# A change to a kernel

A Trainium2 kernel in raw Bass. Each change is traced through the code before it is run; then its result is given, and at the end why.

## The inputs

From the reference program:

~~~python
kernel_name = 'mk_adaln_d1_jaxref_r4_683526'
_drawn_inputs = setup_inputs
def setup_inputs(seed: int=0):
    np.random.seed(seed)
    _w = jnp.asarray
    def _L0_attn_setup():
        import jax, jax.numpy as jnp
        import numpy as np
        import math
        B, T, E = (1, 512, 256)
        H = 16
        D = E // H
        L = 64
        key = jax.random.key(seed)
        ks = jax.random.split(key, 7)
        s = lambda fan: 1.0 / math.sqrt(fan)
        return {'hidden_states': jax.random.normal(ks[0], (B, T, E), dtype=jnp.float32), 'Wq': jax.random.normal(ks[1], (E, E), dtype=jnp.float32) * s(E), 'Wk_down': jax.random.normal(ks[2], (L, E), dtype=jnp.float32) * s(E), 'Wv_down': jax.random.normal(ks[3], (L, E), dtype=jnp.float32) * s(E), 'q_to_latent': jax.random.normal(ks[4], (H, D, L), dtype=jnp.float32) * s(D), 'v_up': jax.random.normal(ks[5], (H, L, D), dtype=jnp.float32) * s(L), 'Wout': jax.random.normal(ks[6], (E, E), dtype=jnp.float32) * s(E)}
    _L0_attn_in = _L0_attn_setup()
    def _L0_ffn_setup():
        import jax, jax.numpy as jnp
        import numpy as np
        import math
        E = 16
        TOP_K = 2
        D = 256
        F = 1024
        SH = 512
        key = jax.random.key(seed)
        ks = jax.random.split(key, 10)
        s = lambda k, shape, fan: jax.random.normal(k, shape, jnp.float32) / np.sqrt(fan)
        return {'x': jax.random.normal(ks[0], (32, 64, D), jnp.float32), 'gate_w': s(ks[1], (E, D), D), 'up_w': s(ks[2], (E, F, D), D), 'up_b': s(ks[3], (E, F), D), 'gw': s(ks[4], (E, F, D), D), 'gb': s(ks[5], (E, F), D), 'down_w': s(ks[6], (E, D, F), F), 'down_b': s(ks[7], (E, D), F), 'sh_gate_w': s(ks[8], (SH, D), D), 'sh_up_w': s(ks[9], (SH, D), D), 'sh_down_w': s(jax.random.fold_in(key, 11), (D, SH), SH)}
    _L0_ffn_in = _L0_ffn_setup()
    _L0_c = _w((lambda *s: np.random.randn(*s).astype(np.float32) * 0.05)(8, 256))
    _L0_wmod = _w((lambda *s: np.random.randn(*s).astype(np.float32) * 0.05)(256, 6 * 256) * 256 ** (-0.5))
    _d = {'L0_attn_hidden_states': _L0_attn_in['hidden_states'], 'L0_attn_Wq': _L0_attn_in['Wq'], 'L0_attn_Wk_down': _L0_attn_in['Wk_down'], 'L0_attn_Wv_down': _L0_attn_in['Wv_down'], 'L0_attn_q_to_latent': _L0_attn_in['q_to_latent'], 'L0_attn_v_up': _L0_attn_in['v_up'], 'L0_attn_Wout': _L0_attn_in['Wout'], 'L0_ffn_gate_w': _L0_ffn_in['gate_w'], 'L0_ffn_up_w': _L0_ffn_in['up_w'], 'L0_ffn_up_b': _L0_ffn_in['up_b'], 'L0_ffn_gw': _L0_ffn_in['gw'], 'L0_ffn_gb': _L0_ffn_in['gb'], 'L0_ffn_down_w': _L0_ffn_in['down_w'], 'L0_ffn_down_b': _L0_ffn_in['down_b'], 'L0_ffn_sh_gate_w': _L0_ffn_in['sh_gate_w'], 'L0_ffn_sh_up_w': _L0_ffn_in['sh_up_w'], 'L0_ffn_sh_down_w': _L0_ffn_in['sh_down_w'], 'L0_c': _L0_c, 'L0_wmod': _L0_wmod}
    _x0 = _d['L0_attn_hidden_states']
    _d['L0_attn_hidden_states'] = jax.random.normal(jax.random.fold_in(jax.random.key(seed), 1), (8, 512, 256), dtype=_x0.dtype)
    del _x0
    return _d
def setup_inputs(seed=0):
    import zlib
    import numpy as np
    out = dict(_drawn_inputs(seed))
    spreads = {}
    factors = {'L0_ffn_up_b': 5.241, 'L0_ffn_gb': 5.091, 'L0_ffn_down_b': 6.25}
    for name, (base, spread) in spreads.items():
        noise = np.random.default_rng([zlib.crc32(name.encode()), seed]).standard_normal(out[name].shape)
        drawn = base * np.exp(spread * noise) if base else spread * noise
        out[name] = jnp.asarray(drawn.astype(out[name].dtype))
    for name, factor in factors.items():
        out[name] = (out[name] * factor).astype(out[name].dtype)
    return out
~~~

## The kernel

This version passes the check below. Parts that the changes do not touch are left out, as marked.

~~~python
from contextlib import ExitStack
import concourse.bass as bass
from concourse import mybir
ALU = mybir.AluOpType
ACT = mybir.ActivationFunctionType
F32 = mybir.dt.float32
F32R = mybir.dt.float32r
BF16 = mybir.dt.bfloat16
I32 = mybir.dt.int32
U32 = mybir.dt.uint32
NB = 8
T = 512
D = 256
NH = 16
DH = 16
NU = 16
NE = 16
# ... lines 18 to 22 left out
ROW = D + NE + D
SPAN = {0: (0, 512), 1: (512, 384), 3: (896, 128), 2: (1024, 256)}
MSPAN = {3: (0, 512), 2: (512, 384), 0: (896, 128), 1: (1024, 256)}
class Lane:
    def __init__(self, sem):
        self.sem, self.n, self.ops, self.seen = sem, 0, [], {}
    def wait(self, *marks):
        for m in marks:
            if m is None:
                continue
            sem, v = m
            if self.seen.get(sem.name, 0) < v:
                self.seen[sem.name] = v
                self.ops.append((None, sem, v))
    def do(self, f):
        self.n += 1
        self.ops.append((f, self.sem, 1))
        return (self.sem, self.n)
    def quiet(self, f):
        self.ops.append((f, None, 0))
    def dma(self, c, f):
        c.n += 16
        self.ops.append((f, c.sem, 16))
        return (c.sem, c.n)
    def last(self):
        return (self.sem, self.n)
# ... lines 49 to 59 left out
def block_program(nc, x, wq, wkd, wvd, q2l, vup, wo, gate, uw, ub, gw, gb, dw, db, sg, su, sd, ct, wmod,
                  cst, cpos, out):
    ctx = ExitStack()
    with ctx:
        def sem(name):
            return ctx.enter_context(nc.semaphore(name))
        def sb_in(stack, name, shape, dt=F32):
            return stack.enter_context(nc.sbuf_tensor(name, shape, dt))
        def dram(name, shape, dt=F32):
            return nc.dram_tensor(name, shape, dt).ap()
        PE, DVE, AC, PL, SP = (Lane(sem(n)) for n in ("s_pe", "s_dve", "s_act", "s_pool", "s_sp"))
        def count(name):
            return Count(sem(name))
        LB = ctx.enter_context(nc.psum_tensor("LB", [128, 1536], F32))
        MB = ctx.enter_context(nc.psum_tensor("MB", [128, 1536], F32))
        UB = ctx.enter_context(nc.psum_tensor("UB", [128, 512], F32))
        XB = ctx.enter_context(nc.psum_tensor("XB", [128, 512], F32))
        modD = dram("modD", [NB, 6, D])
        sdD = dram("sdD", [NU, 2, 128, 2, 512])
        udD = dram("udD", [NU, 2, 128, 512])
        rdD = dram("rdD", [NU, 8, 512])
        hD = dram("hD", [NB, 128, 2, 2, 512])
        xD = dram("xD", [NB, 128, 4, D])
        tab = dram("tab", [NB * T, ROW])
        tabv = tab.rearrange("(b k p) r -> b p k r", k=4, p=128)
        outv = out.rearrange("b (k p) d -> b p k d", p=128)
        out2 = out.rearrange("b t d -> (b t) d")
        xv = x.rearrange("b (k p) d -> b p k d", p=128)
        C = sb_in(ctx, "C", [128, 512])
        ident, Gm, Lm, iotaf = C[:, 0:128], C[:, 128:256], C[:, 256:384], C[:, 384:512]
        LG = sb_in(ctx, "LG", [128, 512])
        ubT = sb_in(ctx, "ubT", [128, NE, 8])
        gbT = sb_in(ctx, "gbT", [128, NE, 8])
# ... lines 93 to 118 stand in the diff
        grr = sb_in(pro, "grr", [128, 96])
        modS = sb_in(pro, "modS", [NB, 6 * D])
        modA = sb_in(pro, "modA", [NB, 2, D])
        modB = sb_in(pro, "modB", [NB, 2, D])
        WM = sb_in(pro, "WM", [128, 2, 3 * 512])
# ... lines 124 to 148 stand in the diff
        c_nm = [count(f"c_nm{i}") for i in range(2)]
        c_u = [count(f"c_u{i}") for i in range(2)]
        c_ur = [count(f"c_ur{i}") for i in range(2)]
        c_bt = [count(f"c_bt{i}") for i in range(2)]
        c_gt = count("c_gt")
        c_d8 = [count(f"c_d8{i}") for i in range(2)]
        c_rd = [count(f"c_rd{i}") for i in range(2)]
        c_h2, c_hd, c_xd = count("c_h2"), count("c_hd"), count("c_xd")
        raw = {"wq": wqr[:], "wo": wor[:]}
        kd, vd, q2, vu = (kdr[:, i, :] for i in range(4))
# ... lines 159 to 190 stand in the diff
        m = DVE.do(lambda e: e.tensor_scalar(sT, sT, 1.0, None, ALU.add))
        DVE.wait(m)
        m = DVE.do(lambda e: e.reciprocal(sT, sT))
# ... lines 194 to 259 stand in the diff
                f = (lambda e, i=i, c=c, a=a, b=b: e.matmul(ps, a(c), b(c), start=(i == 0), stop=(i == 5)))
                if i < 5:
                    PE.quiet(f)
                else:
                    m = PE.do(f)
            return m
        def stats(b, blocks, stt, mvt):
            for k in blocks:
                m = DVE.do(lambda e, k=k: e.bn_stats(stt[:, k, :], X[:, b % 4, k, :]))
            return m
        def moments(stt, mvt, rst, nmt, after, free):
            DVE.wait(after, free)
            for k in range(4):
                m = DVE.do(lambda e, k=k: e.bn_aggr(mvt[:, k, :], stt[:, k, :]))
# ... lines 274 to 280 stand in the diff
        def stats1(b):
            DVE.wait(m_xl[b], s.get("rs1"))
            s["s1", b] = stats(b, range(4), st, mv)
        def moments1(b):
            s["m1", b] = s["rs1"] = moments(st, mv, rs, nm1, s["s1", b], s.get(("xh", b - 1)))
        def scale1(b, half):
            AC.wait(s["m1", b], s.get(("hTp", b - 1)), m_xl[b])
            for k in (2 * half, 2 * half + 1):
# ... lines 289 to 325 stand in the diff
                for r, part in enumerate((0, 1, 0) if kind == 0 else (0, 0, 1)):
# ... lines 327 to 345 stand in the diff
            base = 64 * (u % 2)
            PE.wait(s["stack", u, k // 4])
            for bank, blocks in ((0, (3,)), (1, (2, 0)), (2, (1,))):
                PE.wait(mfree[bank])
                for i in blocks:
                    o, w = MSPAN[i]
                    m = PE.do(lambda e, i=i, o=o, w=w: e.matmul(MB[:, o:o + w], QS[base:base + 48, k, i * 128:(i + 1) * 128],
                                                               KS[base:base + 48, k, 0:w], start=True, stop=True))
                DVE.wait(m, s.get(("nmT", u - 1, k // 4)))
                for i in blocks:
                    o, w = MSPAN[i]
                    DVE.wait(s.get(("junk", i)))
                    mfree[bank] = s["junk", i] = DVE.do(lambda e, i=i, o=o, w=w: e.tensor_tensor_reduce(
                        junk[:, o:o + w], MB[:, o:o + w], MK[:, 512 - w:512], 1.0, -3e38, ALU.add, ALU.max,
                        NM[:, k // 4, 4 * (k % 4) + i:4 * (k % 4) + i + 1]))
            s["nm", u, k] = mfree[2]
            if k % 4 == 3:
# ... lines 363 to 374 stand in the diff
                m = SP.dma(c_nm[half], lambda e, r=r, src=src: e.dma_start(
                    QS[base + r:base + r + 1, 4 * half:4 * half + 4, :].rearrange("p h (i t) -> p (h i) t", t=128).bitcast(F32),
                    src[half][:].bitcast(F32)))
            s["nmd", u, half] = m
        def main(u, k):
            base = 64 * (u % 2)
            n = (8 * u + k)
            slot = n % NP
            PE.wait(s["stack", u, k // 4], s["nmd", u, k // 4])
            for bank, blocks in ((0, (0,)), (1, (1, 3)), (2, (2,))):
                PE.wait(lfree[bank])
                for j in blocks:
                    o, w = SPAN[j]
                    m = PE.do(lambda e, j=j, o=o, w=w: e.matmul(LB[:, o:o + w], KS[base:base + 50, k, j * 128:(j + 1) * 128],
# ... lines 389 to 391 left out
            s["main", u, k] = m
            AC.wait(m0, s.get(("pvn", n - NP)))
            lfree[0] = m1 = AC.do(lambda e: e.activation(P[slot][:, 0:512], LB[:, 0:512], ACT.Exp))
            AC.wait(m)
            m2 = AC.do(lambda e: e.activation(P[slot][:, 512:1280], LB[:, 512:1280], ACT.Exp))
            lfree[1] = lfree[2] = m2
            PL.wait(m2)
            d1 = P[slot][:, 0:1024].rearrange("p (a t) -> p a t", a=2)[:, :, 0:128]
            d2 = P[slot][:, 896:1152].rearrange("p (a t) -> p a t", a=2)
            for dd in (d1, d2):
                m = PL.do(lambda e, dd=dd: e.affine_select(out=dd, in_=dd, compare_op=ALU.is_ge, fill=0.0, base=0,
                                                          pattern=[[0, 2], [1, 128]], channel_multiplier=-1))
            s["P", n] = m
        def pv(u, g):
            b, c = u // 2, u % 2
            PE.wait(s["V", b, 0], s["V", b, 1], ufree[0])
            for h in range(4):
                PE.wait(s["P", 8 * u + 4 * g + h])
            for j in range(4):
                o, w = SPAN[j]
                for h in range(4):
                    slot = (8 * u + 4 * g + h) % NP
                    hd = 8 * c + 4 * g + h
                    m = PE.do(lambda e, j=j, o=o, w=w, h=h, slot=slot, hd=hd: e.matmul(
                        UB[32 * h:32 * h + 32, 128 * j:512], V[b % 2][:, j, hd, :], P[slot][:, o:o + w],
# ... lines 417 to 419 left out
            s["pv", u, g] = m
            AC.wait(m, s.get(("uw", u - 1, g)))
            m = ufree[0] = AC.do(lambda e: e.activation(Us[g][:], UB[:], ACT.Copy))
            SP.wait(m)
            s["uw", u, g] = SP.dma(c_u[g], lambda e: e.dma_start(udD[u, g], Us[g][:]))
        def denominators(u):
            SP.wait(s["uw", u, 0], s["uw", u, 1], s.get(("rdw", u - 2)))
            for g in range(2):
                src = udD[u, g].rearrange("(h r) (c t) -> h r c t", r=32, t=32)[:, DH, :, :]
                m = SP.dma(c_d8[u % 2], lambda e, g=g, src=src: e.dma_start(D8[u % 2][64 * g:64 * g + 64, :], src))
            s["d8", u] = m
        def inverses(u):
            DVE.wait(s["d8", u])
            m = DVE.do(lambda e: e.reciprocal(D8[u % 2][:], D8[u % 2][:]))
            SP.wait(m)
            s["rdw", u] = SP.dma(c_rd[u % 2], lambda e: e.dma_start(rdD[u].rearrange("h (c t) -> (h c) t", t=32), D8[u % 2][:]))
        def gather_heads(u):
            SP.wait(s["rdw", u], s.get(("norm", u - 2)))
            for g in range(2):
                src = udD[u, g].rearrange("(h r) t -> h r t", r=32)
                SP.dma(c_ur[u % 2], lambda e, g=g, src=src: e.dma_start(HT[u % 2][64 * g:64 * g + 64, :], src[:, 0:DH, :]))
            s["ur", u] = SP.dma(c_ur[u % 2], lambda e: e.dma_start(
                DN[u % 2][:], rdD[u].unsqueeze(1).broadcast_to([8, DH, 512])))
        def normalise(u):
            b, c = u // 2, u % 2
            PL.wait(s["ur", u], s.get(("hn", u - 1)))
            s["norm", u] = PL.do(lambda e: e.tensor_tensor(nf[:], HT[u % 2][:], DN[u % 2][:], ALU.mult))
        def split_heads(u):
            b, c = u // 2, u % 2
            m = s["norm", u]
            AC.wait(m, s.get(("out", b - 1, 1)))
# ... lines 451 to 466 stand in the diff
            m = s["x2p"] = s["x2", b, i] = PL.do(lambda e: e.tensor_tensor(xs, xs, tf[:], ALU.add))
        def stats2(b, i):
            DVE.wait(s["x2", b, i], s.get("rs2"))
            s["s2", b] = stats(b, (2 * i, 2 * i + 1), st2, mv2)
            if i == 1:
                SP.wait(s["x2", b, 0], s["x2", b, 1])
                s["xd", b] = SP.dma(c_xd, lambda e: e.dma_start(xD[b], X[:, b % 4, :, :]))
        def moments2(b):
            s["rs2"] = moments(st2, mv2, rs2, nm2, s["s2", b], s.get("th"))
        def scale2(b, half):
            AC.wait(s["rs2"], s.get(("h2", b - 1)))
            for k in (2 * half, 2 * half + 1):
                m = AC.do(lambda e, k=k: e.activation(th[:, k, :], X[:, b % 4, k, :], ACT.Identity, bias=nm2[:, k:k + 1],
                                                      scale=rs2[:, k:k + 1]))
            s["th"] = s["th", b, half] = m
        def shift2(b, half):
            ks = slice(2 * half, 2 * half + 2)
            PL.wait(s["th", b, half], s.get(("h2T", b - 1, 1)), s.get(("tabw", b - 1)), m_bt[b])
            m = PL.do(lambda e: e.tensor_tensor(th[:, ks, :], th[:, ks, :], BT[b % 2][:, 1:2, :].broadcast_to([128, 2, D]), ALU.mult))
            PL.wait(m)
            m = PL.do(lambda e: e.tensor_tensor(H2[:, ks, :], th[:, ks, :], BT[b % 2][:, 2:3, :].broadcast_to([128, 2, D]), ALU.add))
            s["h2", b] = m
            if half == 1:
                SP.wait(m)
# ... lines 491 to 546 stand in the diff
                    scale2(b - 2, 1)
                    if b + 2 < NB:
                        SP.wait(s["th", b - 2, 1])
                        load_x(b + 2, s["xd", b - 2])
                if old2 and k in (0, 2):
                    shift2(b - 2, k // 2)
            else:
# ... lines 554 to 562 stand in the diff
                    scores(b - 2)
                if old and k == 6:
                    moments2(b - 1)
                if old and k == 7:
# ... lines 567 to 572 stand in the diff
                if u + 1 < NU:
                    maxima(u + 1, k)
                if k == 4 and u < NU:
# ... lines 576 to 590 stand in the diff
            return sb_in(ctx, name, shape, dt)
        WG = [[sb(f"WG{i}{p}", [128, 2, F], F32R) for p in "hl"] for i in range(2)]
        WU = [[sb(f"WU{i}{p}", [128, 2, F], F32R) for p in "hl"] for i in range(2)]
        WD = [sb(f"WD{p}", [128, 8, D], F32R) for p in "hl"]
        WR = [sb(f"WR{i}", [128, 2048]) for i in range(2)]
        SIL = [sb(f"SIL{i}", [128, 512]) for i in range(2)]
        HF = [sb(f"HF{i}", [128, 512]) for i in range(2)]
        HTh, HTl = sb("HTh", [128, 8, 512], F32R), sb("HTl", [128, 8, 512], F32R)
        XT = [sb(f"XT{i}", [128, 2, 2, 512], F32R) for i in range(2)]
        EO = sb("EO", [128, 4, D])
        tb = [sb(f"tb{i}", [128, D]) for i in range(2)]
        DB = [sb(f"DB{i}", [128, D]) for i in range(2)]
# ... lines 603 to 608 left out
        XL = sb_in(B, "XL", [128, 4, D])
        GBt = [sb_in(B, f"GBt{i}", [128, D]) for i in range(2)]
        S = sb_in(B, "S", [128, 512])
# ... lines 612 to 619 left out
        XG = [sb(f"XG{i}", [128, 4, ROW]) for i in range(2)]
        c_wr = [count(f"c_wr{i}") for i in range(2)]
        c_xt = [count(f"c_xt{i}") for i in range(2)]
        c_xl, c_st, c_out, c_cp = count("c_xl"), count("c_st"), count("c_out"), count("c_cp")
        c_gb = [count(f"c_gb{i}") for i in range(2)]
        c_db = [count(f"c_db{i}") for i in range(2)]
        c_xg = [count(f"c_xg{i}") for i in range(2)]
        c_sc = count("c_sc")
        for lane in (PE, DVE, AC, PL, SP):
# ... lines 629 to 633 left out
        def piece(dst, src, k, n):
# ... lines 635 to 637 left out
            m = SP.dma(c_wr[i], lambda e: e.dma_start(WR[i][:, 0:k * n].rearrange("p (k n) -> p k n", k=k), src))
# ... lines 639 to 647 left out
            def cut(j):
                ks, cs = cuts[j]
                def f(free=None):
                    AC.wait(m, free)
                    mh = AC.do(lambda e: e.activation(dst[0][:, ks, cs], rv[:, ks, cs], ACT.Copy))
                    DVE.wait(m, mh, free)
                    ml = DVE.do(lambda e: e.tensor_tensor(dst[1][:, ks, cs], rv[:, ks, cs], dst[0][:, ks, cs].bitcast(F32),
                                                          ALU.subtract))
# ... lines 656 to 663 left out
        def glu(m, i, wg, wu, xt, ready, bg, bu, slot, hfree, mid):
            ps = (LB, MB)[i]
            PE.wait(ready, setfree[i][0])
            cs = slice(128 * m, 128 * m + 128)
            mg = terms3(ps[:, 0:512], lambda k: wg[0][:, k, cs], lambda k: wg[1][:, k, cs],
# ... lines 669 to 671 left out
            mu = terms3(ps[:, 512:1024], lambda k: wu[0][:, k, cs], lambda k: wu[1][:, k, cs],
                        lambda k: xt[:, 0, k, :], lambda k: xt[:, 1, k, :])
            AC.wait(mg, s.get(("hf", i)))
            ms = setfree[i][0] = AC.do(lambda e: e.activation(SIL[i][:], ps[:, 0:512], ACT.Silu, bias=bg))
            flush()
            DVE.wait(mu, ms, s.get(("ht", i)))
            mf = setfree[i][1] = s["hf", i] = DVE.do(lambda e: e.scalar_tensor_tensor(
                out=HF[i][:], in0=ps[:, 512:1024], scalar=bu, in1=SIL[i][:], op0=ALU.add, op1=ALU.mult))
            def split():
                AC.wait(mf, hfree)
                mh = AC.do(lambda e: e.activation(HTh[:, slot, :], HF[i][:], ACT.Copy))
                PL.wait(mf, mh, hfree)
# ... lines 684 to 687 left out
        def down(q, slots, last):
            ps = (LB, MB)[q % 2][:, 1024:1280]
# ... lines 690 to 707 left out
        def score_v():
            AC.wait(*ends)
# ... lines 710 to 721 left out
        def spread_v():
            DVE.wait(c["ST"])
            m = c["PT"] = DVE.do(lambda e: e.tensor_copy(PT[:], UB[:]))
            SP.wait(m)
            for k in range(4):
                dst = tab.rearrange("(b k p) r -> k p b r", k=4, p=128)[k, :, :, D:D + NE]
# ... lines 728 to 731 left out
        def bit(n):
            def v():
                if n < 29:
                    DVE.wait(c["mm"])
# ... lines 736 to 764 left out
        def tie_v():
            DVE.wait(c["mm"])
# ... lines 767 to 779 left out
        def pos_v():
# ... lines 781 to 783 left out
            DVE.wait(c["mm"])
# ... lines 785 to 793 left out
        def val_v():
            mt = c["tk"]
            DVE.wait(c["mm"])
# ... lines 797 to 816 left out
        def index(e_):
# ... lines 818 to 833 left out
            PL.wait(m, c["stored"], s.get(("eo", e_ - 2)))
# ... lines 835 to 839 left out
        def turn(e_, ck):
# ... lines 841 to 843 left out
            AC.wait(m, s.get(("glu", e_ - 2)))
            m1 = AC.do(lambda e: e.activation(XT[e_ % 2][:, 0, ck, :], XB[:], ACT.Copy))
            DVE.wait(m, m1)
# ... lines 847 to 850 left out
        for dst, src, k, n in (([w[:, :, 0:SH] for w in WG[1]], sg, 2, SH), ([w[:, :, 0:SH] for w in WU[1]], su, 2, SH),
                               ([w[:, 0:4, :] for w in WD], sd, 4, D)):
# ... lines 853 to 871 left out
        for b in range(NB):
# ... lines 873 to 895 left out
            for q in range(4):
                ps, m = down(q, [4 * (b % 2) + j for j in range(4)], None)
# ... lines 898 to 916 left out
        PL.wait(c["V4"], c["stored"], s["outb", NB - 1])
# ... lines 918 to 930 left out
        for e_ in range(NE):
# ... lines 932 to 958 left out
            PL.wait(scat[0])
            for q in range(4):
                ps, m = down(q, list(range(8)), None)
# ... lines 962 to 970 left out
                PL.wait(m)
# ... lines 972 to 982 left out
        PL.wait(scat[0])
# ... lines 984 to 999 left out
def constants():
    import numpy as np
    p = np.arange(128)
    cst = np.zeros((128, 512), np.float32)
# ... lines 1004 to 1013 left out
def kernel(**inputs):
# ... lines 1015 to 1021 left out
    cst, cpos = constants()
# ... lines 1023 to 1054 left out
~~~

## The check

Each version is built for the chip and then run in the instruction-level simulator with its race detector on. The run must end, and the outputs must be finite and agree with the reference within bounds. A version can fail by a data race, a semaphore race, a deadlock, NaN or inf, wrong values, a read of memory that it has not written, or a refusal by the build. The simulator fills memory that was never written with NaN and refuses most reads of bytes that still belong to an earlier tile.

## Change 1, to the kernel above

~~~diff
--- before.py
+++ after.py
@@ -93,26 +93,46 @@
         A = ExitStack()
         def sa(name, shape, dt=F32):
             return sb_in(A, name, shape, dt)
+        W = {"wo": (sa("woh", [128, 2, 256], F32R), sa("wol", [128, 2, 256], F32R))}
+        GPh, GPl = sa("GPh", [128, 2, 240], F32R), sa("GPl", [128, 2, 240], F32R)
+        X = sa("X", [128, 4, 4, D])
+        HT = [sa(f"HT{i}", [128, 512]) for i in range(2)]
+        DN = [sa(f"DN{i}", [128, 512]) for i in range(2)]
+        D8 = [sa(f"D8{i}", [128, 32]) for i in range(2)]
+        nf = sa("nf", [128, 512])
+        HNh = sa("HNh", [128, 2, 512], F32R)
+        HNl = sa("HNl", [128, 2, 512], F32R)
+        BT = [sa(f"BT{i}", [128, 3, D]) for i in range(2)]
+        tf = sa("tf", [128, 2, D])
+        th = sa("th", [128, 4, D])
+        H2 = sa("H2", [128, 4, D])
+        h2 = sa("h2", [128, 2, 2, 512], F32R)
+        halfc = sa("halfc", [128, 4])
+        st2 = sa("st2", [128, 4, 6])
+        mv2 = sa("mv2", [128, 4, 2])
+        rs2 = sa("rs2", [128, 4])
+        nm2 = sa("nm2", [128, 4])
+        for n in ("wq", "wk", "wv"):
+            W[n] = (sa(n + "h", [128, 2, 256], F32R), sa(n + "l", [128, 2, 256], F32R))
         MK = sa("MK", [128, 512])
-        W = {n: (sa(n + "h", [128, 2, 256], F32R), sa(n + "l", [128, 2, 256], F32R)) for n in ("wq", "wk", "wv", "wo")}
-        GPh, GPl = sa("GPh", [128, 2, 240], F32R), sa("GPl", [128, 2, 240], F32R)
         modT = sa("modT", [128, 2, 2, NB])
         QS = sa("QS", [128, 8, 512], F32R)
         KS = sa("KS", [128, 8, 512], F32R)
-        X = sa("X", [128, 4, 4, D])
         xh = sa("xh", [128, 4, D])
         st = sa("st", [128, 4, 6])
         mv = sa("mv", [128, 4, 2])
         rs = sa("rs", [128, 4])
-        halfc = sa("halfc", [128, 4])
         nm1 = sa("nm1", [128, 4])
-        nm2 = sa("nm2", [128, 4])
-        D8 = [sa(f"D8{i}", [128, 32]) for i in range(2)]
         hf = sa("hf", [128, 2, 512])
         hh = sa("hh", [128, 2, 512], F32R)
         hl = sa("hl", [128, 2, 512], F32R)
         ST = [sa(f"ST{i}", [128, 2, 512], F32R) for i in range(4)]
         V = [sa(f"V{i}", [128, 4, NH, 32]) for i in range(2)]
+        NM = sa("NM", [128, 2, 16])
+        NMh = [sa(f"NMh{i}", [16, 128], F32R) for i in range(2)]
+        NMl = [sa(f"NMl{i}", [16, 128], F32R) for i in range(2)]
+        junk = sa("junk", [128, 1280], BF16)
+        Us = [sa(f"Us{i}", [128, 512]) for i in range(2)]
         pro = ExitStack()
         wqr, wor = sb_in(pro, "wqr", [128, 512]), sb_in(pro, "wor", [128, 512])
         kdr = sb_in(pro, "kdr", [64, 4, 256])
@@ -124,25 +144,8 @@
         pro.close()
         NP = 6
         P = [sa(f"P{i}", [128, 1280]) for i in range(NP)]
-        NM = sa("NM", [128, 2, 16])
-        NMh = [sa(f"NMh{i}", [16, 128], F32R) for i in range(2)]
-        NMl = [sa(f"NMl{i}", [16, 128], F32R) for i in range(2)]
-        junk = sa("junk", [128, 1280], BF16)
-        Us = [sa(f"Us{i}", [128, 512]) for i in range(2)]
-        HT = [sa(f"HT{i}", [128, 512]) for i in range(2)]
-        DN = [sa(f"DN{i}", [128, 512]) for i in range(2)]
-        nf = sa("nf", [128, 512])
-        HNh = sa("HNh", [128, 2, 512], F32R)
-        HNl = sa("HNl", [128, 2, 512], F32R)
-        BT = [sa(f"BT{i}", [128, 3, D]) for i in range(2)]
-        tf = sa("tf", [128, 2, D])
-        th = sa("th", [128, 4, D])
-        st2 = sa("st2", [128, 4, 6])
-        mv2 = sa("mv2", [128, 4, 2])
-        rs2 = sa("rs2", [128, 4])
-        H2 = sa("H2", [128, 4, D])
-        h2 = sa("h2", [128, 2, 2, 512], F32R)
         c_in, c_mod, c_mr = count("c_in"), count("c_mod"), count("c_mr")
+        c_in0, c_in1, c_in2 = count("c_in0"), count("c_in1"), count("c_in2")
         c_x = [count(f"c_x{i}") for i in range(4)]
         c_w = [count(f"c_w{i}") for i in range(4)]
         c_q = [count(f"c_q{i}") for i in range(4)]
@@ -159,32 +162,42 @@
         gr = grr[:, 0:32]
         cT = grr[:, 32:48]
         sT = grr[:, 64:80]
-        m_c = SP.dma(c_mod, lambda e: e.dma_start(cT.rearrange("p (k b) -> p k b", k=2), ct.rearrange("(k p) b -> p k b", p=128)))
-        m_wm = SP.dma(c_mod, lambda e: e.dma_start(WM[:], wmod.rearrange("(k p) n -> p k n", p=128)))
-        SP.dma(c_in, lambda e: e.dma_start(C[:], cst))
-        m_xl = {}
+        m_xl, m_bt = {}, {}
         def load_x(b, free=None):
             SP.wait(free)
             m_xl[b] = SP.dma(c_x[b % 4], lambda e: e.dma_start(X[:, b % 4, :, :], xv[b]))
+        def load_bt(b, free=None):
+            SP.wait(free, m_modD)
+            for i, r in enumerate((2, 4, 3)):
+                m_bt[b] = SP.dma(c_bt[b % 2], lambda e, i=i, r=r: e.dma_start(
+                    BT[b % 2][:, i, :], modD[b, r:r + 1, :].broadcast_to([128, D])))
+            SP.dma(c_gt, lambda e: e.dma_start(tab[b * T:(b + 1) * T, D + NE:ROW], modD[b, 5:6, :].broadcast_to([T, D])))
+        wmv = wmod.rearrange("(k p) n -> p k n", p=128)
         load_x(0)
+        SP.dma(c_in0, lambda e: e.dma_start(cT.rearrange("p (k b) -> p k b", k=2), ct.rearrange("(k p) b -> p k b", p=128)))
+        m_wm = SP.dma(c_in0, lambda e: e.dma_start(WM[:, :, 0:512], wmv[:, :, 0:512]))
+        m_cst = SP.dma(c_in1, lambda e: e.dma_start(C[:], cst))
+        for dst, src in ((kd, wkd), (vd, wvd), (q2, q2l), (vu, vup)):
+            m_kv = SP.dma(c_in2, lambda e, dst=dst, src=src: e.dma_start(dst, src))
         for n, src in (("wq", wq), ("wo", wo)):
             SP.dma(c_in, lambda e, n=n, src=src: e.dma_start(raw[n].rearrange("p (k n) -> p k n", k=2), src.rearrange("(k p) n -> p k n", p=128)))
-        for dst, src in ((kd, wkd), (vd, wvd), (q2, q2l), (vu, vup)):
-            SP.dma(c_in, lambda e, dst=dst, src=src: e.dma_start(dst, src))
         SP.dma(c_in, lambda e: e.dma_start(gr.rearrange("p (k n) -> p k n", k=2), gate.rearrange("(k p) n -> p k n", p=128)))
         SP.dma(c_in, lambda e: e.dma_start(MK[:], cpos[:, 0:512]))
         SP.dma(c_in, lambda e: e.dma_start(ubT[:].rearrange("p e m -> p (e m)"), ub))
         m_in = SP.dma(c_in, lambda e: e.dma_start(gbT[:].rearrange("p e m -> p (e m)"), gb))
-        for b in range(1, 4):
+        load_x(1)
+        m_wm2 = SP.dma(c_mod, lambda e: e.dma_start(WM[:, :, 512:], wmv[:, :, 512:]))
+        for b in range(2, 4):
             load_x(b)
-        DVE.do(lambda e: e.memset(GPh[:].bitcast(F32), 0.0))
-        DVE.do(lambda e: e.memset(GPl[:].bitcast(F32), 0.0))
-        DVE.do(lambda e: e.memset(halfc[:], -0.5))
-        DVE.do(lambda e: e.memset(LG[:], 0.0))
+        m_half = PL.do(lambda e: e.memset(halfc[:], -0.5))
+        PL.do(lambda e: e.memset(KS[32:64, :, :].bitcast(F32), 1.0))
+        m_ks = PL.do(lambda e: e.memset(KS[96:128, :, :].bitcast(F32), 1.0))
         for i in range(2):
-            DVE.do(lambda e, i=i: e.memset(V[i][:], 1.0))
-        DVE.do(lambda e: e.memset(KS[32:64, :, :].bitcast(F32), 1.0))
-        m_ms = DVE.do(lambda e: e.memset(KS[96:128, :, :].bitcast(F32), 1.0))
+            m_vs = PL.do(lambda e, i=i: e.memset(V[i][:], 1.0))
+        PL.do(lambda e: e.memset(GPh[:].bitcast(F32), 0.0))
+        PL.do(lambda e: e.memset(GPl[:].bitcast(F32), 0.0))
+        m_gp = PL.do(lambda e: e.memset(LG[:], 0.0))
+        s = {}
         AC.wait(m_wm)
         m = AC.do(lambda e: e.activation(sT, cT, ACT.Exp, scale=-1.0))
         DVE.wait(m)
@@ -194,66 +207,59 @@
         DVE.wait(m)
         m_sT = DVE.do(lambda e: e.tensor_tensor(sT, sT, cT, ALU.mult))
         PE.wait(m_sT, m_wm)
-        for g in range(3):
-            for k in range(2):
-                m = PE.do(lambda e, g=g, k=k: e.matmul(LB[0:NB, g * 512:(g + 1) * 512], sT[:, 8 * k:8 * k + 8],
-                                                      WM[:, k, g * 512:(g + 1) * 512], start=(k == 0), stop=(k == 1)))
-        m_modp = m
         for c4 in range(4):
             for k in range(2):
                 m = PE.do(lambda e, c4=c4, k=k: e.matmul(UB[:, c4 * 8:c4 * 8 + 8], WM[:, k, c4 * 128:(c4 + 1) * 128],
                                                         sT[:, 8 * k:8 * k + 8], start=(k == 0), stop=(k == 1)))
-        DVE.wait(m, m_modp)
-        m = DVE.do(lambda e: e.tensor_copy(modT[:].rearrange("p a c b -> p (a c b)"), UB[:, 0:32]))
-        m_modT0 = m
-        DVE.wait(m)
-        m_modT = DVE.do(lambda e: e.tensor_scalar(modT[:, 1, :, :], modT[:, 1, :, :], 1.0, None, ALU.add))
-        m = DVE.do(lambda e: e.tensor_copy(modS[:], LB[0:NB, :]))
-        DVE.wait(m)
-        gates = modS[:].rearrange("p (a r d) -> p a r d", a=2, r=3)[:, :, 2, :]
-        m1 = DVE.do(lambda e: e.scalar_tensor_tensor(out=modA[:], in0=gates, scalar=-1.0, in1=gates, op0=ALU.mult, op1=ALU.max))
-        DVE.wait(m1)
-        DVE.do(lambda e: e.tensor_scalar(modA[:], modA[:], 0.25, None, ALU.max))
-        m2 = DVE.do(lambda e: e.tensor_scalar(modB[:], gates, 0.0, 2.0, ALU.is_ge, ALU.mult))
-        DVE.wait(m2)
-        m2 = DVE.do(lambda e: e.tensor_scalar(modB[:], modB[:], -1.0, None, ALU.add))
-        DVE.wait(m2)
-        DVE.do(lambda e: e.tensor_tensor(gates, modA[:], modB[:], ALU.mult))
-        m = DVE.do(lambda e: e.tensor_scalar(modS[:, 4 * D:5 * D], modS[:, 4 * D:5 * D], 1.0, None, ALU.add))
-        SP.wait(m)
-        m_modD = SP.dma(c_mr, lambda e: e.dma_start(modD.rearrange("b r d -> b (r d)"), modS[:]))
-        m_bt = {}
-        def load_bt(b, free=None):
-            SP.wait(free, m_modD)
-            for i, r in enumerate((2, 4, 3)):
-                m_bt[b] = SP.dma(c_bt[b % 2], lambda e, i=i, r=r: e.dma_start(
-                    BT[b % 2][:, i, :], modD[b, r:r + 1, :].broadcast_to([128, D])))
-            SP.dma(c_gt, lambda e: e.dma_start(tab[b * T:(b + 1) * T, D + NE:ROW], modD[b, 5:6, :].broadcast_to([T, D])))
-        load_bt(0)
-        load_bt(1)
-        PE.wait(m_in)
-        PE.wait(m)
+        m_modp = m
+        PE.wait(m_kv)
         for dst, (a, r) in ((0, (kd, q2)), (1, (vd, vu))):
             for c in range(2):
-                m = PE.do(lambda e, dst=dst, a=a, r=r, c=c: e.matmul(MB[:, dst * 512 + c * 256:dst * 512 + c * 256 + 256],
-                                                                    a[:, c * 128:(c + 1) * 128], r, start=True, stop=True))
-        DVE.wait(m, m_in, m_ms)
+                m_fold = PE.do(lambda e, dst=dst, a=a, r=r, c=c: e.matmul(
+                    MB[:, dst * 512 + c * 256:dst * 512 + c * 256 + 256], a[:, c * 128:(c + 1) * 128], r, start=True, stop=True))
         srcs = {"wk": MB[:, 0:512], "wv": MB[:, 512:1024], "wq": raw["wq"], "wo": raw["wo"]}
-        for n in ("wq", "wk", "wv", "wo"):
+        def split_weight(n):
+            DVE.wait(m_fold, m_in)
             h_, l_ = (W[n][i][:].rearrange("p k n -> p (k n)") for i in range(2))
-            s_ = srcs[n]
-            m = DVE.do(lambda e, h_=h_, s_=s_: e.tensor_copy(h_, s_))
-            DVE.wait(m)
-            m_w = DVE.do(lambda e, h_=h_, s_=s_, l_=l_: e.tensor_tensor(l_, s_, h_.bitcast(F32), ALU.subtract))
-        grv = gr.rearrange("p (k n) -> p k n", k=2)
-        m = DVE.do(lambda e: e.tensor_copy(GPh[:, :, 112:128], grv))
-        DVE.wait(m)
-        m_w = DVE.do(lambda e: e.tensor_tensor(GPl[:, :, 112:128], grv, GPh[:, :, 112:128].bitcast(F32), ALU.subtract))
-        xfree = [m_w]
-        ufree = [m_modT0]
-        lfree = [m, m, m]
-        mfree = [m_w, m_w, m_w]
-        s = {}
+            m = DVE.do(lambda e: e.tensor_copy(h_, srcs[n]))
+            DVE.wait(m)
+            return DVE.do(lambda e: e.tensor_tensor(l_, srcs[n], h_.bitcast(F32), ALU.subtract))
+        def column_mod():
+            DVE.wait(m_modp)
+            m = DVE.do(lambda e: e.tensor_copy(modT[:].rearrange("p a c b -> p (a c b)"), UB[:, 0:32]))
+            DVE.wait(m)
+            return m, DVE.do(lambda e: e.tensor_scalar(modT[:, 1, :, :], modT[:, 1, :, :], 1.0, None, ALU.add))
+        def split_gate():
+            grv = gr.rearrange("p (k n) -> p k n", k=2)
+            DVE.wait(m_in, m_gp)
+            m = DVE.do(lambda e: e.tensor_copy(GPh[:, :, 112:128], grv))
+            DVE.wait(m)
+            return DVE.do(lambda e: e.tensor_tensor(GPl[:, :, 112:128], grv, GPh[:, :, 112:128].bitcast(F32), ALU.subtract))
+        def row_mod():
+            PE.wait(m_wm2)
+            for g in range(3):
+                for k in range(2):
+                    m = PE.do(lambda e, g=g, k=k: e.matmul(LB[0:NB, g * 512:(g + 1) * 512], sT[:, 8 * k:8 * k + 8],
+                                                          WM[:, k, g * 512:(g + 1) * 512], start=(k == 0), stop=(k == 1)))
+            DVE.wait(m)
+            m = m_l = DVE.do(lambda e: e.tensor_copy(modS[:], LB[0:NB, :]))
+            DVE.wait(m)
+            gates = modS[:].rearrange("p (a r d) -> p a r d", a=2, r=3)[:, :, 2, :]
+            m = DVE.do(lambda e: e.scalar_tensor_tensor(out=modA[:], in0=gates, scalar=-1.0, in1=gates, op0=ALU.mult, op1=ALU.max))
+            DVE.do(lambda e: e.tensor_scalar(modB[:], gates, 0.0, 2.0, ALU.is_ge, ALU.mult))
+            DVE.wait(m)
+            DVE.do(lambda e: e.tensor_scalar(modA[:], modA[:], 0.25, None, ALU.max))
+            DVE.wait(DVE.last())
+            m = DVE.do(lambda e: e.tensor_scalar(modB[:], modB[:], -1.0, None, ALU.add))
+            DVE.wait(m)
+            DVE.do(lambda e: e.tensor_tensor(gates, modA[:], modB[:], ALU.mult))
+            m = DVE.do(lambda e: e.tensor_scalar(modS[:, 4 * D:5 * D], modS[:, 4 * D:5 * D], 1.0, None, ALU.add))
+            SP.wait(m)
+            return m_l, SP.dma(c_mr, lambda e: e.dma_start(modD.rearrange("b r d -> b (r d)"), modS[:]))
+        xfree = [None]
+        ufree = [None]
+        lfree = [None] * 3
+        mfree = [None] * 3
         def terms3(ps, lh, ll, rh, rl):
             seq = [(c, a, b) for c in range(2) for a, b in ((lh, rh), (lh, rl), (ll, rh))]
             for i, (c, a, b) in enumerate(seq):
@@ -274,7 +280,7 @@
             DVE.wait(m)
             DVE.do(lambda e: e.tensor_scalar(rst[:], mvt[:, :, 1], EPS, None, ALU.add))
             m = DVE.do(lambda e: e.tensor_scalar(nmt[:], mvt[:, :, 0], -1.0, None, ALU.mult))
-            PL.wait(m)
+            PL.wait(m, m_half)
             m = PL.do(lambda e: e.tensor_tensor(rst[:], rst[:], halfc[:], ALU.pow))
             PL.wait(m)
             return PL.do(lambda e: e.tensor_tensor(nmt[:], nmt[:], rst[:], ALU.mult))
@@ -289,37 +295,39 @@
                 m = AC.do(lambda e, k=k: e.activation(xh[:, k, :], X[:, b % 4, k, :], ACT.Identity, bias=nm1[:, k:k + 1],
                                                       scale=rs[:, k:k + 1]))
             s["xh", b] = m
-        def hT(b, c):
-            PE.wait(s["xh", b], xfree[0])
+        def hT(b, c, bk=0):
+            ps, free = ((XB, xfree), (UB, ufree))[bk]
+            PE.wait(s["xh", b], free[0], m_cst)
             for k in range(4):
-                m = PE.do(lambda e, k=k: e.transpose(XB[:, k * 128:(k + 1) * 128], xh[:, k, c * 128:(c + 1) * 128], ident))
+                m = PE.do(lambda e, k=k: e.transpose(ps[:, k * 128:(k + 1) * 128], xh[:, k, c * 128:(c + 1) * 128], ident))
             s["hTp", b] = m
             AC.wait(m, s.get(("hs", b - 1, c)), m_modT)
-            m = xfree[0] = AC.do(lambda e: e.activation(hf[:, c, :], XB[:], ACT.Identity, bias=modT[:, 0, c, b:b + 1],
+            m = free[0] = AC.do(lambda e: e.activation(hf[:, c, :], ps[:], ACT.Identity, bias=modT[:, 0, c, b:b + 1],
                                                         scale=modT[:, 1, c, b:b + 1]))
             DVE.wait(m, s.get(("proj", b - 1)))
             m = DVE.do(lambda e: e.tensor_copy(hh[:, c, :], hf[:, c, :]))
             PL.wait(m, s.get(("proj", b - 1)))
             s["hs", b, c] = PL.do(lambda e: e.tensor_tensor(hl[:, c, :], hf[:, c, :], hh[:, c, :].bitcast(F32), ALU.subtract))
-        def qk(b, c, kind):
+        def qk(b, c, kind, bk=0):
+            ps, free = ((XB, xfree), (UB, ufree))[bk]
             u = 2 * b + c
             sl = 2 * (u % 2) + kind
             wh, wl = W["wk" if kind else "wq"]
-            PE.wait(s["hs", b, 0], s["hs", b, 1], xfree[0])
-            m = terms3(XB[:], lambda k: wh[:, k, c * 128:(c + 1) * 128], lambda k: wl[:, k, c * 128:(c + 1) * 128],
+            PE.wait(s["hs", b, 0], s["hs", b, 1], free[0])
+            m = terms3(ps[:], lambda k: wh[:, k, c * 128:(c + 1) * 128], lambda k: wl[:, k, c * 128:(c + 1) * 128],
                        lambda k: hh[:, k, :], lambda k: hl[:, k, :])
             sc = 1.0 if kind else 0.125
             AC.wait(m, s.get(("stw", u - 2, kind)))
-            m1 = AC.do(lambda e: e.activation(ST[sl][:, 0, :], XB[:], ACT.Copy, scale=sc))
+            m1 = AC.do(lambda e: e.activation(ST[sl][:, 0, :], ps[:], ACT.Copy, scale=sc))
             DVE.wait(m1, m)
-            m2 = xfree[0] = DVE.do(lambda e: e.scalar_tensor_tensor(out=ST[sl][:, 1, :], in0=XB[:], scalar=sc,
+            m2 = free[0] = DVE.do(lambda e: e.scalar_tensor_tensor(out=ST[sl][:, 1, :], in0=ps[:], scalar=sc,
                                                                    in1=ST[sl][:, 0, :].bitcast(F32), op0=ALU.mult, op1=ALU.subtract))
             SP.wait(m1, m2)
             s["stw", u, kind] = SP.dma(c_w[sl], lambda e: e.dma_start(sdD[u, kind], ST[sl][:].bitcast(F32)))
             s["proj", b] = m
         def stack(u, half):
             base = 64 * (u % 2)
-            SP.wait(s["stw", u, 0], s["stw", u, 1], s.get(("main", u - 2, 4 * half + 3)), m_ms)
+            SP.wait(s["stw", u, 0], s["stw", u, 1], s.get(("main", u - 2, 4 * half + 3)), m_ks)
             hs = slice(4 * half, 4 * half + 4)
             for kind, dst in ((0, QS), (1, KS)):
                 src = sdD[u, kind].rearrange("(h d) k t -> k d h t", d=DH)
@@ -327,19 +335,20 @@
                     m = SP.dma(c_q[2 * (u % 2) + half], lambda e, r=r, part=part, dst=dst, src=src: e.dma_start(
                         dst[base + 16 * r:base + 16 * r + 16, hs, :].bitcast(F32), src[part, :, hs, :]))
             s["stack", u, half] = m
-        def vproj(b, i):
-            PE.wait(s["hs", b, 0], s["hs", b, 1], xfree[0])
+        def vproj(b, i, bk=0):
+            ps, free = ((XB, xfree), (UB, ufree))[bk]
+            PE.wait(s["hs", b, 0], s["hs", b, 1], free[0])
             wh, wl = W["wv"]
             for j in range(2):
                 t0 = (2 * i + j) * 128
-                m = terms3(XB[:, j * 256:(j + 1) * 256], lambda k, t0=t0: hh[:, k, t0:t0 + 128],
+                m = terms3(ps[:, j * 256:(j + 1) * 256], lambda k, t0=t0: hh[:, k, t0:t0 + 128],
                            lambda k, t0=t0: hl[:, k, t0:t0 + 128], lambda k: wh[:, k, :], lambda k: wl[:, k, :])
-            AC.wait(m, s.get(("pv", 2 * (b - 2) + 1, 1)), m_ms)
+            AC.wait(m, s.get(("pv", 2 * (b - 2) + 1, 1)), m_vs)
             for j in range(2):
                 k2 = 2 * i + j
                 mm = AC.do(lambda e, k2=k2, j=j: e.activation(V[b % 2][:, k2, :, 0:DH],
-                                                             XB[:, j * 256:(j + 1) * 256].rearrange("p (h d) -> p h d", d=DH), ACT.Copy))
-            xfree[0] = mm
+                                                             ps[:, j * 256:(j + 1) * 256].rearrange("p (h d) -> p h d", d=DH), ACT.Copy))
+            free[0] = mm
             s["V", b, i] = mm
             s["proj", b] = m
         def maxima(u, k):
@@ -363,12 +372,12 @@
                 s["nmall", u, k // 4] = list(mfree)
         def put_max(u, half):
             base = 64 * (u % 2)
-            PE.wait(*s["nmall", u, half], s["nm", u, 4 * half + 3], ufree[0])
-            m = s["nmT", u, half] = PE.do(lambda e: e.transpose(UB[0:16, 0:128], NM[:, half, :], ident))
+            PE.wait(*s["nmall", u, half], s["nm", u, 4 * half + 3])
+            m = s["nmT", u, half] = PE.do(lambda e: e.transpose(MB[0:16, 1280:1408], NM[:, half, :], ident))
             AC.wait(m, s.get(("nmd", u - 1, half)))
-            m1 = AC.do(lambda e: e.activation(NMh[half][:], UB[0:16, 0:128], ACT.Copy, scale=-1.0))
+            m1 = AC.do(lambda e: e.activation(NMh[half][:], MB[0:16, 1280:1408], ACT.Copy, scale=-1.0))
             DVE.wait(m1, m)
-            m2 = ufree[0] = DVE.do(lambda e: e.scalar_tensor_tensor(out=NMl[half][:], in0=UB[0:16, 0:128], scalar=-1.0,
+            m2 = mfree[2] = DVE.do(lambda e: e.scalar_tensor_tensor(out=NMl[half][:], in0=MB[0:16, 1280:1408], scalar=-1.0,
                                                                    in1=NMh[half][:].bitcast(F32), op0=ALU.mult, op1=ALU.subtract))
             SP.wait(m1, m2, s.get(("main", u - 2, 4 * half + 3)))
             for r, src in ((48, NMh), (49, NMl)):
@@ -451,16 +460,17 @@
             mh = AC.do(lambda e: e.activation(HNh[:, c, :], nf[:], ACT.Copy))
             PL.wait(mh, s.get(("out", b - 1, 1)))
             s["hn", u] = PL.do(lambda e: e.tensor_tensor(HNl[:, c, :], nf[:], HNh[:, c, :].bitcast(F32), ALU.subtract))
-        def outproj(b, i):
+        def outproj(b, i, bk=0):
+            ps, free = ((XB, xfree), (UB, ufree))[bk]
             wh, wl = W["wo"]
-            PE.wait(s["hn", 2 * b], s["hn", 2 * b + 1], xfree[0])
+            PE.wait(s["hn", 2 * b], s["hn", 2 * b + 1], free[0])
             for j in range(2):
                 t0 = (2 * i + j) * 128
-                m = terms3(XB[:, j * 256:(j + 1) * 256], lambda k, t0=t0: HNh[:, k, t0:t0 + 128],
+                m = terms3(ps[:, j * 256:(j + 1) * 256], lambda k, t0=t0: HNh[:, k, t0:t0 + 128],
                            lambda k, t0=t0: HNl[:, k, t0:t0 + 128], lambda k: wh[:, k, :], lambda k: wl[:, k, :])
             s["out", b, i] = m
             DVE.wait(m, m_bt[b], s.get("x2p"))
-            m = xfree[0] = DVE.do(lambda e: e.tensor_tensor(tf[:], XB[:].rearrange("p (k d) -> p k d", k=2),
+            m = free[0] = DVE.do(lambda e: e.tensor_tensor(tf[:], ps[:].rearrange("p (k d) -> p k d", k=2),
                                                             BT[b % 2][:, 0:1, :].broadcast_to([128, 2, D]), ALU.mult))
             PL.wait(m)
             xs = X[:, b % 4, 2 * i:2 * i + 2, :]
@@ -491,56 +501,77 @@
                 s["tabw", b] = SP.dma(c_h2, lambda e: e.dma_start(tabv[b][:, :, 0:D], H2[:]))
                 if b + 2 < NB:
                     load_bt(b + 2, m)
-        def h2T(b, c):
-            PE.wait(s["h2", b], xfree[0])
+        def h2T(b, c, bk=0):
+            ps, free = ((XB, xfree), (UB, ufree))[bk]
+            PE.wait(s["h2", b], free[0])
             for k in range(4):
-                m = PE.do(lambda e, k=k: e.transpose(XB[:, k * 128:(k + 1) * 128], H2[:, k, c * 128:(c + 1) * 128], ident))
+                m = PE.do(lambda e, k=k: e.transpose(ps[:, k * 128:(k + 1) * 128], H2[:, k, c * 128:(c + 1) * 128], ident))
             s["h2T", b, c] = m
             AC.wait(m, s.get(("sc", b - 1)), s.get(("hd", b - 1)))
-            m1 = AC.do(lambda e: e.activation(h2[:, 0, c, :], XB[:], ACT.Copy))
+            m1 = AC.do(lambda e: e.activation(h2[:, 0, c, :], ps[:], ACT.Copy))
             DVE.wait(m1, m)
-            m = s["h2s", b, c] = xfree[0] = DVE.do(lambda e: e.tensor_tensor(h2[:, 1, c, :], XB[:], h2[:, 0, c, :].bitcast(F32), ALU.subtract))
-        def scores(b):
-            PE.wait(s["h2s", b, 0], s["h2s", b, 1], xfree[0])
+            m = s["h2s", b, c] = free[0] = DVE.do(lambda e: e.tensor_tensor(h2[:, 1, c, :], ps[:], h2[:, 0, c, :].bitcast(F32), ALU.subtract))
+        def scores(b, bk=0):
+            ps, free = ((XB, xfree), (UB, ufree))[bk]
+            PE.wait(s["h2s", b, 0], s["h2s", b, 1], free[0])
             o = 112 - 16 * b
-            m = s["sc", b] = terms3(XB[:], lambda k: GPh[:, k, o:o + 128], lambda k: GPl[:, k, o:o + 128],
+            m = s["sc", b] = terms3(ps[:], lambda k: GPh[:, k, o:o + 128], lambda k: GPl[:, k, o:o + 128],
                                     lambda k: h2[:, 0, k, :], lambda k: h2[:, 1, k, :])
             DVE.wait(m, s.get("lg"))
-            s["lg"] = xfree[0] = DVE.do(lambda e: e.tensor_tensor(LG[:], LG[:], XB[:], ALU.add))
+            s["lg"] = free[0] = DVE.do(lambda e: e.tensor_tensor(LG[:], LG[:], ps[:], ALU.add))
             SP.wait(s["h2s", b, 1])
             s["hd", b] = SP.dma(c_hd, lambda e: e.dma_start(hD[b], h2[:].bitcast(F32)))
-        for b in range(2):
-            stats1(b)
-            moments1(b)
-            scale1(b, 0)
-            scale1(b, 1)
-            if b == 0:
-                hT(0, 0)
-                hT(0, 1)
+        stats1(0)
+        moments1(0)
+        m, m_modT = column_mod()
+        ufree[0] = m
+        scale1(0, 0)
+        scale1(0, 1)
         for c in range(2):
-            qk(0, c, 0)
-            qk(0, c, 1)
+            hT(0, c, c)
+        split_weight("wq")
+        m_qk = split_weight("wk")
+        PE.wait(m_qk)
+        for c in range(2):
+            qk(0, c, 0, 0)
+            qk(0, c, 1, 1)
             stack(c, 0)
             stack(c, 1)
-        vproj(0, 0)
-        vproj(0, 1)
-        hT(1, 0)
-        hT(1, 1)
+        m_v = split_weight("wv")
+        mfree[0] = mfree[1] = mfree[2] = m_v
+        stats1(1)
+        moments1(1)
+        scale1(1, 0)
+        scale1(1, 1)
+        PE.wait(m_v)
         for k in range(8):
             maxima(0, k)
+            if k == 0:
+                vproj(0, 0, 0)
+            if k == 1:
+                vproj(0, 1, 1)
+            if k in (2, 3):
+                hT(1, k - 2, k - 2)
             if k == 4:
                 put_max(0, 0)
+        m, m_modD = row_mod()
+        lfree[0] = lfree[1] = lfree[2] = m
+        split_weight("wo")
+        m_w = split_gate()
+        load_bt(0)
+        load_bt(1)
         AC.wait(m_w, m_modD)
+        PE.wait(m_w)
         def chores(u, k):
             b = u // 2
             new, old, old2 = b + 1 < NB, 1 <= b <= NB, 2 <= b <= NB + 1
             if u % 2 == 0:
                 if new and k < 4:
-                    qk(b + 1, k // 2, k % 2)
+                    qk(b + 1, k // 2, k % 2, int(k == 2))
                 if new and k in (4, 5):
-                    vproj(b + 1, k - 4)
+                    vproj(b + 1, k - 4, 0)
                 if old2 and k in (6, 7):
-                    h2T(b - 2, k - 6)
+                    h2T(b - 2, k - 6, int(k == 6))
                 if b + 2 < NB and k in (5, 6, 7):
                     (lambda: stats1(b + 2), lambda: moments1(b + 2), lambda: scale1(b + 2, 0))[k - 5]()
                 if old2 and k == 0:
@@ -554,9 +585,9 @@
                 if b + 2 < NB and k == 0:
                     scale1(b + 2, 1)
                 if b + 2 < NB and k in (1, 2):
-                    hT(b + 2, k - 1)
+                    hT(b + 2, k - 1, int(k == 2))
                 if old and k in (3, 4):
-                    outproj(b - 1, k - 3)
+                    outproj(b - 1, k - 3, 0)
                 if old and k in (4, 5):
                     stats2(b - 1, k - 4)
                 if old2 and k == 5:
@@ -567,6 +598,10 @@
                     scale2(b - 1, 0)
         for u in range(NU + 4):
             for k in range(8):
+                if k == 1 and u < NU:
+                    put_max(u, 1)
+                if k == 5 and u + 1 < NU:
+                    put_max(u + 1, 0)
                 chores(u, k)
                 if u < NU:
                     main(u, k)
@@ -576,15 +611,11 @@
                     pv(u, 0)
                 if k == 0 and 1 <= u <= NU:
                     pv(u - 1, 1)
-                if k == 1 and u < NU:
-                    put_max(u, 1)
-                if k == 5 and u + 1 < NU:
-                    put_max(u + 1, 0)
                 if 1 <= u <= NU and k in (1, 3, 4, 6, 7):
                     {1: denominators, 3: inverses, 4: gather_heads, 6: normalise, 7: split_heads}[k](u - 1)
                 if k in (3, 7) and 2 <= u + 2 < NU:
                     stack(u + 2, k // 4)
-        counts = [c_in, c_mod, c_mr, c_gt, c_h2, c_hd, c_xd] + c_x + c_w + c_q + c_nm + c_u + c_ur + c_bt + c_d8 + c_rd
+        counts = [c_in, c_in0, c_in1, c_in2, c_mod, c_mr, c_gt, c_h2, c_hd, c_xd] + c_x + c_w + c_q + c_nm + c_u + c_ur + c_bt + c_d8 + c_rd
         ends = [q.last() for q in (PE, DVE, AC, PL)] + [(c.sem, c.n) for c in counts]
         A.close()
         def sb(name, shape, dt=F32):
~~~

### Trace

1. The hunks, in order.
- @93: SBUF order of stack `A` changes; `NM`, `junk`, `Us`, `HT`, `DN`, `BT`, `h2` and others move before `pro`.
- @124: only `P` follows `pro.close()`; new counts `c_in0`, `c_in1`, `c_in2`.
- @159: loads are split over those counts; `WM` loads in two parts (`m_wm`, `m_wm2` on `c_mod`); memsets move from DVE to Pool (`m_half`, `m_ks`, `m_vs`, `m_gp`).
- @194: the prologue becomes `split_weight`, `column_mod`, `split_gate`, `row_mod`; the free lists start as `None`.
- @274: `PL.wait(m, m_half)`.
- @289, @327, @451, @491: `hT`, `qk`, `vproj`, `outproj`, `h2T`, `scores` choose `XB` or `UB` by `bk`.
- @363: `put_max` moves from `UB` to `MB[0:16, 1280:1408]` and sets `mfree[2]`.
- @491 (rest), @554: new prologue order; `bk` values in `chores`.
- @567, @576: `put_max` runs before `chores`; `counts` grows.

2. SBUF space. Before, the moved tiles came after `pro.close()` and could take the bytes of `pro`. Now they stay live beside `pro`. Bytes per partition:
- `ctx`: `C` 2048, `LG` 2048, `ubT` and `gbT` 1024: 5120.
- First group: `wo` 4096, `GP` 3840, `X` 16384, `HT` 4096, `DN` 4096, `D8` 256, `nf` 2048, `HN` 8192, `BT` 6144, `tf` 2048, `th` 4096, `H2` 4096, `h2` 8192, statistics 176: 67760.
- Second group: weights 12288, `MK` 2048, `modT` 128, `QS` and `KS` 32768, `xh` 4096, statistics 160, `hf`/`hh`/`hl` 12288, `ST` 16384, `V` 16384, `NM` 128, `NMh`/`NMl` 2048, `junk` 2560, `Us` 4096: 105376.
- `pro`: 4096 + 4096 + 384 + 6144 + 4096 + 12288 = 31104. `P`: 30720.

The peak is 178256 + 31104 = 209360 bytes. The Trainium skill, "SBUF — State Buffer", gives about 208 KiB usable, 212992 bytes. The margin is about 3,500 bytes before alignment. The old peak with `P` was 208976, so growth is 384 bytes.

3. `P` over `pro`. `P` is 384 bytes smaller than `pro` and lies on its bytes. The first write is the `Exp` in `main(0,0)`, after `AC.wait(m_w, m_modD)`. `m_w` is the last prologue DVE instruction, after the reads of `wqr`, `wor`, `gr`, `modA`, `modB`. `m_modD` covers the DMA out of `modS`, which follows the `row_mod` matmuls on `WM` and `sT`. The `kdr` matmuls precede `m_fold`, which DVE waited for.

4. Split DMA counts. `m_wm` is `c_in0` at 32, both DMAs. `m_cst` is 16, `m_kv` 64, `m_in` the full 96, `m_wm2` 16. Every wait takes a total. `row_mod` reads `WM[:, k, 0:1536]`; PE has seen `m_wm` and now `m_wm2`. `MK` is read in `maxima` after DVE's `m_in` wait in `split_weight`. `ident` is covered by `m_cst` in `hT`.

5. Pool memsets. `halfc` is closed by `m_half`, `KS` by `m_ks` in `stack`, `V` by `m_vs` (the second memset) in `vproj`, `GPh`, `GPl` and `LG` by `DVE.wait(m_in, m_gp)`. Does `maxima` read the memset rows of `KS`? It waits on `s["stack"]`, whose DMAs follow `m_ks`.

6. `row_mod` inner order. DVE issues a: `modA`, b: `modB`, waits a, c: `max` on `modA`, waits `DVE.last()` (c's count), d: `modB` add, waits d, then the product into `gates`. The lane semaphore reaches c's count only with a and b counted as well. The DMA waits the last count. `modS` columns `4*D:5*D` are disjoint from `gates`.

7. Prologue `UB`. The `m_modp` matmuls write `UB[:, 0:32]`; `column_mod` reads after `m_modp`; `ufree[0] = m`. `hT(0,1,1)` waits `free[0]`, then `qk(0,0,1,1)`, `qk(0,1,1,1)`, `vproj(0,1,1)`, `hT(1,1,1)` each wait for the previous reader. `m_modT` is bound before `hT(0,0,0)`. `XB` starts with `None`, and no printed line touches it earlier.

8. Prologue `MB`. The fold fills banks 0 and 1. `mfree` becomes `m_v`, the last DVE read, and `maxima(0,0)` waits on it. `wv` for `vproj` is closed by `PE.wait(m_v)`, `wq` and `wk` by `m_qk`, `wo` and `GP` by `PE.wait(m_w)`. `lfree` is the `LB` copy `m_l`.

9. Is `hh` overwritten too early? `hT(1,0,0)` at k=2 waits `s["proj", 0]`, last set by `vproj(0,1,1)` at k=1. The ACT write to `hf` waits `("hs", 0, c)`. `scale1(1, ·)` waits `("hTp", 0)`. All readers are covered.

10. `put_max` in bank 2 of `MB`. Columns 1024 to 1535 form bank 2, shared with `MSPAN[1] = (1024, 256)`. The Trainium skill, "PSUM — Partial Sum Buffer", says two engines in one bank and quadrant collide even at disjoint columns. `put_max` waits `nmall[u, half]` and `nm[u, 4*half+3]`, not the current `mfree[2]`.
- `put_max(0,0)` follows `maxima(0,4)`, whose bank-2 read is later than `nm[0,3]`.
- `put_max(0,1)` at u=0, k=1 follows `maxima(1,0)`, later than `nm[0,7]`.
- `put_max(u+1,0)` at k=5 follows `maxima(u+1,4)`.

11. Trip `put_max(0,0)`. In `maxima(0,4)` PE waits `mfree[2]` (the k=3 read), writes `MB[:, 1024:1280]`, and DVE then runs `tensor_tensor_reduce` on `MB[:, 1024:1280]`, all 128 partitions. PE's next instruction is the transpose into `MB[0:16, 1280:1408]`. Its waits are k=3 marks that PE has already passed. `Lane.wait` drops them. No `k == 4` chore intervenes. The transpose therefore issues directly behind the bank-2 matmul. It waits on nothing from the k=4 reduce, and that reduce waits only on the matmul `m` and `junk`. The PE write in quadrant 0 of bank 2 and the DVE read of bank 2 are unordered.

12. The same bank again. The ACT copy `MB[0:16, 1280:1408]` waits only the transpose and `nmd`, so it is also unordered against that DVE reduce. The next writer is safe: `mfree[2] = m2` follows `m1`, and `maxima(0,5)` waits on it. Lines 363 to 371 are partly left out; the printed `nmall` is set only under `k % 4 == 3`, so it cannot hold the k=4 read. The old target `UB` had no such neighbour.

13. Main loop, remaining places. `put_max(u,1)` at k=1 precedes `main(u,4)`, which needs `nmd[u,1]`. `UB` users in `chores` and `pv` all wait and reset `ufree[0]`. `pv(u-1,1)` at k=0, `qk(..., 1)` at k=2, `pv(u,0)` at k=4 and `h2T(..., 1)` at k=6 form one chain. Each wait names a mark issued earlier in program order, so no cycle arises. Lines 417 to 419, the flags of `pv`, are left out.

14. Weighing. Space fits by the printed sum, and the semaphore totals hold. The one open finding is steps 11 and 12: a PE write and an ACT read in `MB` bank 2 unordered against a DVE read of that bank, first at `put_max(0,0)`, then at `put_max(u,1)` and `put_max(u+1,0)` on almost every trip. The bytes are disjoint, so the finding is a bank conflict. The forecast is a data race by PSUM bank conflict, with a refusal for space as a distant second.

Verdict before the run: it fails with a data race (chance of passing: 17 in 100).

### Result

The version failed with a data race.

~~~text
RaceCondition: Serialization hazard (Pool instruction with Q7 core 2 writing SBUF partitions 32-47 then Pool instruction with Q7 core 0 writing SBUF partitions 32-47): the earlier instruction is Pool instruction #5 and engine Pool is only synchronized with Pool instructions through #4 when the current instruction issues; two Q7 cores both reading, or both writing, the same 16 SBUF partitions at the same time can corrupt data and hang the Pool engine (seen on trn2 hardware). Make the Pool engine wait for the earlier instruction's completion before it issues the current one.
Earlier instruction:
I-3103 :  PL Memset out=[dt.float32@halfc_set:[[4, 128], [1, 4]]] mode=Const constant=3204448256  update:S[s_pool]++1
Current instruction:
I-3104 :  PL Memset out=[dt.float32@KS_set+131072:[[4096, 32], [1, 4096]]] mode=Const constant=1065353216  update:S[s_pool]++1
~~~

## Trying a fix

The message names two Pool memsets: instruction #5 on `halfc`, whose Q7 core 2 writes partitions 32-47, and the next on `KS[32:64]`, whose core 0 writes them. Pool counts cores from the operand's start partition, so starting at 32 renumbers them. Moving the memsets to Pool set this off; Pool has waited only through #4. After the `KS` pair the same slip recurs: `V[0]` starts at 0, so its cores 2, 3, 6 and 7 meet partitions written by cores 0 and 1. The `KS` memsets touch disjoint partitions. A repair needs a Pool wait before and after the pair; this keeps all memsets on Pool. Separately, steps 10 to 12 hold: `put_max` must also wait for the current `mfree[2]`, the newest DVE read of `MB` bank 2.

~~~diff
--- before.py
+++ after.py
@@ -191,6 +191,8 @@
             load_x(b)
         m_half = PL.do(lambda e: e.memset(halfc[:], -0.5))
+        PL.wait(m_half)
         PL.do(lambda e: e.memset(KS[32:64, :, :].bitcast(F32), 1.0))
         m_ks = PL.do(lambda e: e.memset(KS[96:128, :, :].bitcast(F32), 1.0))
+        PL.wait(m_ks)
         for i in range(2):
             m_vs = PL.do(lambda e, i=i: e.memset(V[i][:], 1.0))
@@ -373,5 +375,5 @@
         def put_max(u, half):
             base = 64 * (u % 2)
-            PE.wait(*s["nmall", u, half], s["nm", u, 4 * half + 3])
+            PE.wait(*s["nmall", u, half], s["nm", u, 4 * half + 3], mfree[2])
             m = s["nmT", u, half] = PE.do(lambda e: e.transpose(MB[0:16, 1280:1408], NM[:, half, :], ident))
             AC.wait(m, s.get(("nmd", u - 1, half)))
~~~

`m_half` completes before the `KS` pair, and `m_ks` counts both `KS` memsets before `V` starts; the later printed Pool operands start at partition 0. The `mfree[2]` wait orders the transpose, and through it the ACT copy, after the DVE read of bank 2. Every added wait names a mark already issued, so no cycle arises, and no space or count changes. The remaining risk is a fault that the early stop hid, in the left-out lines or the new prologue order. Chance of passing: 83 in 100.

The patched version passed the check.

The run confirms that the patched version passes in the simulator; it was not run on a chip. `PL.wait(m_half)` cures the reported fault with real order, and `PL.wait(m_ks)` orders `V[0]` after the `KS` pair; both give up the memsets' overlap there. "A repair needs a Pool wait before and after the pair" holds only for these memsets on Pool in the order as written, and there in the sense of a wait or an explicit drain in each place: with the `KS` pair issued first, one wait after it would serve. No run tested the `V` wait or the `mfree[2]` wait alone.

## Why change 1 failed

The deciding rule comes from the message: two Q7 cores must not both read, or both write, the same 16 partitions at the same time. The Trainium skill, "GPSIMD Engine Reference", says consecutive Pool instructions are no barrier between cores. Before the change these memsets ran on DVE, where no Q7 cores are involved. The message says that the hazard can corrupt data and hang the Pool engine, as seen on trn2 hardware.

The trace in hindsight. The outcome was reached by a wrong cause. Steps 11 and 12 decided the forecast, with the bank conflict in `MB`; the run stopped first on two Pool memsets. Step 5 checked the readers of each memset and never compared neighbouring Pool instructions. Step 14 is false in "The one open finding is steps 11 and 12": the Pool memsets were open too. The bank finding matches the code, and the patched version orders it with `mfree[2]`; its failure alone was not run. The sums 209360 and 208976 recount correctly, and the build accepted the space. Step 12 is false in "Lines 363 to 371 are partly left out": `maxima` is printed whole, its `nmall` line in the diff. To that extent "steps 10 to 12 hold" in the try is too wide; the bank finding is not affected. The `pv` flags that step 13 mentions are left out.

To carry over. When instructions move to Pool, compare the partition range of each operand with those of the Pool instructions around it that no wait separates from it, even across different tensors. Where a full-width read or write meets one that starts at another partition, such as `KS[32:64]`, look for a completion wait between them.
